# A change to a kernel

A Trainium2 kernel in raw Bass. Each change is traced through the code before it is run; then its result is given, and at the end why.

## The inputs

The reference program's inputs, by name, type and shape:

~~~text
x: float32 [32, 512, 640]
ctx_2048: float32 [32, 77, 1024]
L0_xattn_to_q_w: float32 [640, 640]
L0_xattn_to_k_w: float32 [1024, 640]
L0_xattn_to_v_w: float32 [1024, 640]
L0_xattn_to_k_object_w: float32 [1024, 640]
L0_xattn_to_v_object_w: float32 [1024, 640]
L0_xattn_to_k_others_w: float32 [1024, 640]
L0_xattn_to_v_others_w: float32 [1024, 640]
L0_xattn_to_k_ip_w: float32 [1024, 640]
L0_xattn_to_v_ip_w: float32 [1024, 640]
L0_xattn_to_out_w: float32 [640, 640]
L0_xattn_to_out_b: float32 [640]
~~~

## The kernel

This version passes the check below. Parts that the changes do not touch are left out, as marked.

~~~python
import concourse.bass as bass
from concourse import mybir
from contextlib import ExitStack
F32, F32R = mybir.dt.float32, mybir.dt.float32r
ALU = mybir.AluOpType
ACT = mybir.ActivationFunctionType
AX = mybir.AxisListType
B, S, C = 32, 512, 640
N_TXT, CA = 77, 1024
HD = 32
P = 128
CC = C // P
KC = CA // P
QT = S // P
HG = P // HD
GK = HG * N_TXT
SQ = 32
KB = -(-N_TXT // SQ)
ROW = (HG - 1) * N_TXT + KB * SQ + 1
MOVES = KB * (P // SQ)
CQ = C // (P // SQ)
SCALE = HD ** -0.5
TOK = B * N_TXT
HALF = C // 2
DMA = 16
TB = 256
BLOCKS = -(-TOK // TB)
LAST = TOK - (BLOCKS - 1) * TB
HEAD = 2
PAIRS = (BLOCKS - 1 - HEAD) // 2
TAIL = range(HEAD + 2 * PAIRS, BLOCKS)
WSLOTS = 8
CSLOTS = 4
CTILES = TB // P
def orders(*steps):
    return [[(word[0], int(word[1:] or 0)) for word in step.split()] for step in steps]
TENSOR = orders("S0 S1 S2 S3 Q0 Q1 Q2 Q3 Q4 V O0",
                "S0 S1 S2 S3 Q0 Q1 Q2 Q3 Q4 O1 V O2",
                "S0 S1 S2 S3 Q0 Q1 Q2 Q3 Q4 O3 V O4",
                "S0 S1 S2 S3 Q0 Q1 Q2 Q3 Q4 O5 V O6",
                "S0 S1 S2 S3 O7 Q0 Q1 Q2 Q3 Q4 V")
SCALAR = orders("S0 S1 S2 S3 Q V",
                "S0 S1 S2 S3 Q V",
                "S0 S1 S2 S3 Q V",
                "S0 S1 S2 S3 Q X0 X1 X2 V",
                "S0 X3 X4 S1 S2 S3 Q V")
VECTOR = orders("M0 M1 M2 M3 R0 R1 T0 R2 T1 R3 T2 T3 Q V",
                "M0 M1 M2 M3 O0 R0 R1 T0 R2 T1 R3 T2 T3 Q Y0 Y1 O1 V",
                "M0 M1 M2 M3 O2 R0 R1 T0 R2 T1 R3 T2 T3 Q Y2 Y3 O3 V",
                "M0 M1 M2 M3 O4 Y4 R0 R1 T0 R2 T1 R3 T2 T3 Q O5 V",
                "M0 M1 M2 M3 O6 R0 R1 T0 R2 T1 R3 T2 T3 O7 Q V")
POOL = orders("N0 N1 N2 N3",
              "N0 N1 N2 N3 B0",
              "N0 N1 N2 N3 B1 B2",
              "N0 N1 N2 N3 X0 X1 X2 B3",
              "N0 N1 N2 X3 X4 N3")
HALVES = 2 * QT
CREDIT = 16
def tokens_of(j):
    return LAST if isinstance(j, int) and j == BLOCKS - 1 else TB
def blocks(eng, body):
    for j in range(HEAD):
        body(j, j % 2)
    with eng.Fori(0, PAIRS) as i:
        for half in range(2):
            body(2 * i + (HEAD + half), (HEAD + half) % 2)
    for j in TAIL:
        body(j, j % 2)
def cross_attention(nc, x, ctx, wq, wk, wv, wo, bias, out):
    k_scratch = nc.dram_tensor("k_scratch", (2, C, TOK), F32, kind="Internal").ap()
    v_scratch = nc.dram_tensor("v_scratch", (TOK, C), F32, kind="Internal").ap()
    with ExitStack() as stack:
        def sbuf(name, shape, dtype=F32):
            return stack.enter_context(nc.sbuf_tensor(name, shape, dtype))
# ... lines 75 to 80 left out
        x_loaded = stack.enter_context(nc.semaphore("x_loaded"))
# ... lines 82 to 85 left out
def project_context(nc, ctx, wq, wk, wv, wo, kept, k_scratch, v_scratch, x_v, x_loaded):
    with ExitStack() as stack:
        def sbuf(name, shape, dtype=F32):
            return stack.enter_context(nc.sbuf_tensor(name, shape, dtype))
        def sem(name):
            return stack.enter_context(nc.semaphore(name))
# ... lines 92 to 99 left out
        bank = [stack.enter_context(nc.psum_tensor(f"p1_bank{i}", [P, 512], F32)) for i in range(6)]
# ... lines 101 to 112 left out
        WK_CHUNKS, WKV_CHUNKS = KC, 2 * KC
        def loads_by(n):
            return sum(P // SQ if chunks[i][0] is wq else 1 for i in range(n % WSLOTS, n + 1, WSLOTS))
        def splits_at(j, m):
            if not isinstance(j, int) or j >= HEAD:
                return range(0)
            n0, n1 = [(WK_CHUNKS, WKV_CHUNKS), (WKV_CHUNKS, len(chunks))][j]
            each = -(-(n1 - n0) // CC)
            return range(n0 + m * each, min(n0 + (m + 1) * each, n1))
        TU = KC // 2
        VU = CTILES * 2
        def tiles_of(tokens):
            return [(t0, min(P, tokens - t0)) for t0 in range(0, tokens, P)]
        def v_units(tokens):
            return [(t0, rows, hf) for t0, rows in tiles_of(tokens) for hf in range(2)]
        block = stack.enter_context(nc.Block())
        @block.sync
        def _(sp):
            def load_block(j, parity):
                for i, (t0, rows) in enumerate(tiles_of(tokens_of(j))):
                    slot = parity * CTILES + i
                    if not isinstance(j, int) or j >= 2:
                        sp.wait_ge(t_done, TU * (j - 1))
                    sp.dma_start(ctx_raw[0:rows, slot, :], ctx[bass.ds(j * TB + t0, rows), :])\
                      .then_inc(c_loaded[slot], DMA)
            load_block(0, 0)
            for n, (dram, _, k) in enumerate(chunks):
                if n >= WSLOTS:
                    sp.wait_ge(w_split, n - WSLOTS + 1)
                if dram is wq:
                    for i in range(P // SQ):
                        r = i * CQ + k * SQ
                        sp.dma_start(stage[i * SQ:(i + 1) * SQ, n % WSLOTS, :], dram[r:r + SQ, :])\
                          .then_inc(w_loaded[n % WSLOTS], DMA)
                else:
                    sp.dma_start(stage[:, n % WSLOTS, :], dram[k * P:(k + 1) * P, :])\
                      .then_inc(w_loaded[n % WSLOTS], DMA)
                if n == KC - 1:
                    load_block(1, 1)
                if n == 2 * KC + 1:
                    load_block(2, 0)
            load_block(3, 1)
            sp.wait_ge(w_split, len(chunks))
            for i in range(P // SQ):
                sp.dma_start(kept["x_raw"][i * SQ:(i + 1) * SQ, 0, :, :], x_v[0][i]).then_inc(x_loaded, DMA)
            with sp.Fori(0, PAIRS - 1) as i:
                for half in range(2):
                    load_block(2 * i + (4 + half), half)
            for j in TAIL:
                load_block(j, j % 2)
        @block.gpsimd
        def _(pool):
            nc.gpsimd.memset(ident[:, :], 0.0).then_inc(id_zero, 1)
            pool.wait_ge(id_zero, 1)
            nc.gpsimd.affine_select(out=ident[:, :], in_=ident[:, :], compare_op=ALU.not_equal, fill=1.0,
                                    base=0, pattern=[[-1, P]], channel_multiplier=1).then_inc(id_ready, 1)
            def store(j, parity):
                tokens = tokens_of(j)
                for m in range(CC):
                    slot = (parity * CC + m) % 2
                    pool.wait_ge(k_split, CC * j + m + 1)
                    pool.dma_start(k_scratch[:, m * P:(m + 1) * P, bass.ds(j * TB, tokens)].rearrange("s p t -> p s t"),
                                   k_out[:, slot, :, 0:tokens]).then_inc(k_stored[slot], DMA)
                for u, (t0, rows, hf) in enumerate(v_units(tokens)):
                    pool.wait_ge(v_copied, VU * j + u + 1)
                    pool.dma_start(v_scratch[bass.ds(j * TB + t0, rows), hf * HALF:(hf + 1) * HALF],
                                   v_out[0:rows, u % 2, :]).then_inc(v_stored[u % 2], DMA)
            blocks(pool, store)
            for i in range(2):
                pool.wait_ge(k_stored[i], DMA * (CC * BLOCKS // 2))
                pool.wait_ge(v_stored[i], DMA * (VU * BLOCKS // 2))
        @block.scalar
        def _(act):
            def split_weights(which):
                for n in which:
                    _, dst, k = chunks[n]
                    act.wait_ge(w_loaded[n % WSLOTS], DMA * loads_by(n))
                    nc.scalar.activation(dst[:, 0, k, :], stage[:, n % WSLOTS, :], ACT.Copy).then_inc(w_high, 1)
            def context_high(j, parity, u):
                tokens = tokens_of(j)
                if not isinstance(j, int) or j >= 2:
                    act.wait_ge(v_done, VU * (j - 1))
                act.wait_ge(t_done, TU * j + u + 1)
                nc.scalar.activation(ctx_t[parity][:, 0, 2 * u:2 * u + 2, 0:tokens],
                                     t_bank[u % 2][:, 0:2 * tokens].rearrange("p (k t) -> p k t", k=2),
                                     ACT.Copy).then_inc(t_high, 1)
            def keys_high(j, parity, m):
                slot, tokens = (parity * CC + m) % 2, tokens_of(j)
                act.wait_ge(k_done, CC * j + m + 1)
                if not (isinstance(j, int) and CC * j + m < 2):
                    act.wait_ge(k_stored[slot], DMA // 2 * (CC * j + m - slot))
                nc.scalar.activation(k_out[:, slot, 0, 0:tokens].bitcast(F32R), k_bank[slot][:, 0:tokens],
                                     ACT.Copy, scale=SCALE).then_inc(k_high, 1)
            def values(j):
                for u, (_, rows, _) in enumerate(v_units(tokens_of(j))):
                    act.wait_ge(v_done, VU * j + u + 1)
                    if not (isinstance(j, int) and j == 0 and u < 2):
                        act.wait_ge(v_stored[u % 2], DMA * (VU // 2 * j + u // 2))
                    nc.scalar.activation(v_out[0:rows, u % 2, :], v_bank[u % 2][0:rows, 0:HALF],
                                         ACT.Copy).then_inc(v_copied, 1)
            for u in range(TU):
                context_high(0, 0, u)
            split_weights(range(WK_CHUNKS))
            def body(j, parity):
                for m in range(CC):
                    keys_high(j, parity, m)
                    if m < TU and not (isinstance(j, int) and j == BLOCKS - 1):
                        context_high(j + 1, 1 - parity, m)
                    split_weights(splits_at(j, m))
                values(j)
            blocks(act, body)
        @block.vector
        def _(dve):
            def split_weights(which):
                for n in which:
                    _, dst, k = chunks[n]
                    dve.wait_ge(w_high, n + 1)
                    nc.vector.tensor_tensor(dst[:, 1, k, :], stage[:, n % WSLOTS, :], dst[:, 0, k, :].bitcast(F32),
                                            ALU.subtract).then_inc(w_split, 1)
            def context_low(j, parity, u):
                tokens = tokens_of(j)
                dve.wait_ge(t_high, TU * j + u + 1)
                nc.vector.tensor_tensor(ctx_t[parity][:, 1, 2 * u:2 * u + 2, 0:tokens],
                                        t_bank[u % 2][:, 0:2 * tokens].rearrange("p (k t) -> p k t", k=2),
                                        ctx_t[parity][:, 0, 2 * u:2 * u + 2, 0:tokens].bitcast(F32),
                                        ALU.subtract).then_inc(t_split, 1)
            def keys_low(j, parity, m):
                slot, tokens = (parity * CC + m) % 2, tokens_of(j)
                dve.wait_ge(k_high, CC * j + m + 1)
                nc.vector.scalar_tensor_tensor(out=k_out[:, slot, 1, 0:tokens], in0=k_bank[slot][:, 0:tokens],
                                               scalar=SCALE, in1=k_out[:, slot, 0, 0:tokens], op0=ALU.mult,
                                               op1=ALU.subtract).then_inc(k_split, 1)
            for u in range(TU):
                context_low(0, 0, u)
            split_weights(range(WK_CHUNKS))
            def body(j, parity):
                for m in range(CC):
                    keys_low(j, parity, m)
                    if m < TU and not (isinstance(j, int) and j == BLOCKS - 1):
                        context_low(j + 1, 1 - parity, m)
                    split_weights(splits_at(j, m))
            blocks(dve, body)
        @block.tensor
        def _(pe):
            def transposes(j, parity, u):
                tokens = tokens_of(j)
                if not isinstance(j, int) or TU * j + u >= 2:
                    pe.wait_ge(t_split, TU * j + u - 1)
                for i, (t0, rows) in enumerate(tiles_of(tokens)):
                    slot = parity * CTILES + i
                    if u == 0:
                        pe.wait_ge(c_loaded[slot], DMA // 2 * (j - parity) + DMA)
                    for k in range(2):
                        last = nc.tensor.transpose(t_bank[u % 2][:, k * tokens + t0:k * tokens + t0 + rows],
                                                   ctx_raw[0:rows, slot, (2 * u + k) * P:(2 * u + k + 1) * P],
                                                   ident[0:rows, 0:rows])
                last.then_inc(t_done, 1)
            def keys(j, parity, m):
                slot, tokens = (parity * CC + m) % 2, tokens_of(j)
                if not (isinstance(j, int) and CC * j + m < 2):
                    pe.wait_ge(k_split, CC * j + m - 1)
                n = 0
                for k in range(KC):
                    if m == 0 and isinstance(j, int) and j == 0:
                        pe.wait_ge(w_split, k + 1)
                    if m == 0 and k % 2 == 0:
                        pe.wait_ge(t_split, TU * j + k // 2 + 1)
                    for a, b in ((0, 0), (1, 0), (0, 1)):
                        last = nc.tensor.matmul(k_bank[slot][:, 0:tokens], wk_s[:, a, k, m * P:(m + 1) * P],
                                                ctx_t[parity][:, b, k, 0:tokens], start=n == 0, stop=n == 3 * KC - 1)
                        n += 1
                last.then_inc(k_done, 1)
            def values(j, parity):
                if isinstance(j, int) and j == 0:
                    pe.wait_ge(w_split, WKV_CHUNKS)
                for u, (t0, rows, hf) in enumerate(v_units(tokens_of(j))):
                    if not (isinstance(j, int) and j == 0 and u < 2):
                        pe.wait_ge(v_copied, VU * j + u - 1)
                    n = 0
                    for k in range(KC):
                        for a, b in ((0, 0), (1, 0), (0, 1)):
                            last = nc.tensor.matmul(v_bank[u % 2][0:rows, 0:HALF], ctx_t[parity][:, a, k, t0:t0 + rows],
                                                    wv_s[:, b, k, hf * HALF:(hf + 1) * HALF], start=n == 0,
                                                    stop=n == 3 * KC - 1)
                            n += 1
                    last.then_inc(v_done, 1)
            pe.wait_ge(id_ready, 1)
            for u in range(TU):
                transposes(0, 0, u)
            def body(j, parity):
                for m in range(CC):
                    keys(j, parity, m)
                    if m < TU and not (isinstance(j, int) and j == BLOCKS - 1):
                        transposes(j + 1, 1 - parity, m)
                values(j, parity)
            blocks(pe, body)
def attend(nc, x_v, x_rows, bias, out, kept, k_scratch, v_scratch, x_loaded):
    with ExitStack() as stack:
        def sbuf(name, shape, dtype=F32):
            return stack.enter_context(nc.sbuf_tensor(name, shape, dtype))
        def sem(name):
            return stack.enter_context(nc.semaphore(name))
        x_raw, wq_s, wo_s = kept["x_raw"], kept["wq"], kept["wo"]
        bias_all = sbuf("bias_all", [P, C])
        x_blocks = x_raw[:, 0, :, :]
        x_turned = x_raw[:, 1, :, :].rearrange("p n c -> p (n c)").rearrange("p (c s) -> p c s", s=S)
        x_bias = sbuf("x_bias", [P, 2, QT, C])
        x_t = sbuf("x_t", [P, 2, CC, S], F32R)
        q_t = [sbuf(f"q_t{i}", [P, 2, S], F32R) for i in range(2)]
        k_diag = sbuf("k_diag", [P, 2, CC, GK], F32R)
        v_sb = sbuf("v_sb", [N_TXT, CC, P])
        probs = sbuf("probs", [P, QT, ROW])
        turned = [sbuf(f"turned{i}", [P, KB, HG, QT, SQ]) for i in range(2)]
        probs_t = sbuf("probs_t", [KB * SQ, P // SQ, HG, P])
        negmax = sbuf("negmax", [P, 2, QT, HG])
        sums = sbuf("sums", [P, 2, QT, HG])
        rsum = sbuf("rsum", [P, 2, QT, HG])
        o_t = [sbuf(f"o_t{i}", [P, 2, CC, S], F32R) for i in range(2)]
        bank = [stack.enter_context(nc.psum_tensor(f"p2_bank{i}", [P, 512], F32)) for i in range(8)]
        s_bank, q_bank, pv_bank, fill_bank = bank[0:4], bank[4], bank[5], bank[6:8]
        bias_loaded, diag_zero = sem("bias_loaded"), sem("diag_zero")
        k_loaded = [sem(f"k_loaded{i}") for i in range(CC)]
        v_loaded = [sem(f"v_loaded{i}") for i in range(CC)]
        s_done, max_ready, exp_done = sem("s_done"), sem("max_ready"), sem("exp_done")
        rsum_ready, probs_ready = sem("rsum_ready"), sem("probs_ready")
        probs_zero, probs_turned, pv_done = sem("probs_zero"), sem("probs_turned"), sem("pv_done")
        probs_moved = [sem(f"probs_moved{i}") for i in range(2)]
        q_done, q_high, q_ready = sem("q_done"), sem("q_high"), sem("q_ready")
        ot_high, ot_ready = sem("ot_high"), sem("ot_ready")
        xt_turned, xt_high, xt_ready = sem("xt_turned"), sem("xt_high"), sem("xt_ready")
        out_done, out_added = sem("out_done"), sem("out_added")
        x_bias_ready = sem("x_bias_ready")
        x_bias_loaded = [sem(f"x_bias_loaded{i}") for i in range(2)]
        out_stored = [sem(f"out_stored{i}") for i in range(2)]
        out_v = out.rearrange("b (t p) c -> b t p c", p=P)
        def heads_of(t):
            return probs[:, t, 0:GK].rearrange("p (h k) -> p h k", k=N_TXT)
        def tiles_of(columns):
            return columns.rearrange("p (t i q) -> p t i q", t=QT, q=SQ)
        def rows_of(columns):
            return columns.rearrange("p (i t q) -> p t i q", t=QT, q=SQ)
        def squares_of(t):
            whole = probs[:, t, :]
            return bass.AP(whole.tensor, whole.offset, [whole.ap[0], [N_TXT, HG], [SQ, KB], [1, SQ]])
        TILES = CC * QT
        def batches(eng, body):
            body(0, 0, True, False)
            with eng.Fori(0, (B - 2) // 2) as i:
                for half in range(2):
                    body(2 * i + (1 + half), (1 + half) % 2, False, False)
            body(B - 1, (B - 1) % 2, False, True)
        def steps(order, b, parity, first, last):
            for g in range(CC):
                for kind, k in order[g]:
                    left_out = (kind == "O" and first or kind in "XY" and last
                                or kind == "V" and first and g == 0
                                or kind == "Q" and last and g == CC - 1)
                    if not left_out:
                        yield g, (parity + g) % 2, kind, k
        def before(b, g):
            return (b, g - 1) if g > 0 else (b - 1, CC - 1)
        def after(b, g):
            return (b, g + 1) if g < CC - 1 else (b + 1, 0)
        block = stack.enter_context(nc.Block())
        @block.sync
        def _(sp):
            def load_x(b):
                sp.wait_ge(xt_turned, CC * b)
                for i in range(P // SQ):
                    sp.dma_start(x_blocks[i * SQ:(i + 1) * SQ, :, :], x_v[b][i]).then_inc(x_loaded, DMA)
            def load_x_bias(b, parity):
                sp.wait_ge(out_stored[parity], DMA * QT // 2 * (b - parity) + CREDIT)
                sp.dma_start(x_bias[:, parity, :, :], x_rows[b]).then_inc(x_bias_loaded[parity], DMA)
            def load_k(b, g):
                for h in range(HG):
                    r = g * P + h * HD
                    sp.dma_start(k_diag[h * HD:(h + 1) * HD, :, g, h * N_TXT:(h + 1) * N_TXT].bitcast(F32),
                                 k_scratch[:, r:r + HD, bass.ds(b * N_TXT, N_TXT)].rearrange("s p t -> p s t"))\
                      .then_inc(k_loaded[g], DMA)
            def load_v(b, g):
                sp.dma_start(v_sb[:, g, :], v_scratch[bass.ds(b * N_TXT, N_TXT), g * P:(g + 1) * P])\
                  .then_inc(v_loaded[g], DMA)
            def store_out(b, parity, t):
                sp.wait_ge(out_added, HALVES * b + 2 * t + 2 + CREDIT)
                sp.dma_start(out_v[b][t], x_bias[:, parity, t, :]).then_inc(out_stored[parity], DMA)
            def move_probs(b, g, slot):
                n = CC * b + g
                sp.wait_ge(probs_turned, QT * (n + 1))
                if not (isinstance(n, int) and n == 0):
                    sp.wait_ge(pv_done, n)
                for i in range(P // SQ):
                    for kb in range(KB):
                        sp.dma_start(probs_t[kb * SQ:(kb + 1) * SQ, i, :, :].rearrange("p h c -> p (h c)"),
                                     turned[slot][i * SQ:(i + 1) * SQ, kb, :, :, :].rearrange("p h t q -> p (h t q)"))\
                          .then_inc(probs_moved[slot], DMA)
            sp.dma_start(bias_all[:, :], bias.rearrange("(a n) -> a n", a=1).broadcast_to([P, C]))\
              .then_inc(bias_loaded, DMA)
            load_x(1)
            for g in range(CC):
                sp.wait_ge(diag_zero, g + 1)
                load_k(0, g)
                load_v(0, g)
            def body(b, parity, first, last):
                n = CC * b
                for g in range(CC):
                    if not first:
                        for kind, k in TENSOR[g - 1] if g > 0 else ():
                            if kind == "O" and k % 2 == 1:
                                store_out(b - 1, 1 - parity, k // 2)
                    if not last:
                        if not (first and g < 2):
                            sp.wait_ge(pv_done, n + g - 1)
                            if g < 2:
                                load_v(b, g + CC - 2)
                            else:
                                load_v(b + 1, g - 2)
                        sp.wait_ge(s_done, TILES * b + QT * (g + 1))
                        load_k(b + 1, g)
                    elif g < 2:
                        sp.wait_ge(pv_done, n + g - 1)
                        load_v(b, g + CC - 2)
                    if g == 1:
                        load_x_bias(b, parity)
                    if g == 4 and not (isinstance(b, int) and b + 2 >= B):
                        load_x(b + 2)
                    move_probs(b, g, (parity + g) % 2)
                if not first:
                    store_out(b - 1, 1 - parity, QT - 1)
            body(0, 0, True, False)
            with sp.Fori(0, (B - 4) // 2) as i:
                for half in range(2):
                    body(2 * i + (1 + half), (1 + half) % 2, False, False)
# ... lines 445 to 448 left out
            for i in range(2):
                sp.wait_ge(out_stored[i], DMA * QT * B // 2 + CREDIT)
        @block.gpsimd
        def _(pool):
            for g in range(CC):
                nc.gpsimd.memset(k_diag[:, :, g, :].bitcast(F32), 0.0).then_inc(diag_zero, 1)
            nc.gpsimd.memset(probs[:, :, GK:ROW], 0.0).then_inc(probs_zero, 1)
            pool.sem_inc(out_stored[0], CREDIT)
            pool.sem_inc(out_stored[1], CREDIT)
            pool.wait_ge(bias_loaded, DMA)
            def add_bias(b, parity, t):
                pool.wait_ge(x_bias_loaded[parity], DMA // 2 * (b - parity) + DMA)
                nc.gpsimd.tensor_tensor(x_bias[:, parity, t, :], x_bias[:, parity, t, :], bias_all[:, :],
                                        ALU.add).then_inc(x_bias_ready, 1)
            def xt_low_part(b, c):
                pool.wait_ge(xt_high, CC * b + c + 1)
                nc.gpsimd.tensor_tensor(x_t[:, 1, c, :], x_turned[:, c, :], x_t[:, 0, c, :].bitcast(F32),
                                        ALU.subtract).then_inc(xt_ready, 1)
            def normalise(b, g, slot, t):
                pool.wait_ge(rsum_ready, TILES * b + QT * g + t + 1)
                nc.gpsimd.tensor_tensor(heads_of(t), heads_of(t),
                                        rsum[:, slot, t, :].unsqueeze(2).to_broadcast([P, HG, N_TXT]),
                                        ALU.mult).then_inc(probs_ready, 1)
            for c in range(CC):
                xt_low_part(0, c)
            def body(b, parity, first, last):
                for g, slot, kind, k in steps(POOL, b, parity, first, last):
                    if kind == "N":
                        normalise(b, g, slot, k)
                    elif kind == "B":
                        add_bias(b, parity, k)
                    elif kind == "X":
                        xt_low_part(b + 1, k)
            batches(pool, body)
        @block.scalar
        def _(act):
            def exps(b, g, slot, t):
                act.wait_ge(max_ready, TILES * b + QT * g + t + 1)
                if not (isinstance(b, int) and CC * b + g == 0):
                    act.wait_ge(probs_turned, TILES * b + QT * (g - 1) + t + 1)
                for h in range(HG):
                    last = nc.scalar.activation(heads_of(t)[:, h, :], s_bank[t][:, h * N_TXT:(h + 1) * N_TXT],
                                                ACT.Exp, bias=negmax[:, slot, t, h:h + 1],
                                                accum_out=sums[:, slot, t, h:h + 1])
                last.then_inc(exp_done, 1)
            def q_high_part(n, slot):
                act.wait_ge(q_done, n + 1)
                nc.scalar.activation(tiles_of(q_t[slot][:, 0, :]), rows_of(q_bank[:, :]), ACT.Copy).then_inc(q_high, 1)
            def ot_high_part(b, g, parity):
                act.wait_ge(pv_done, CC * b + g + 1)
                nc.scalar.activation(o_t[parity][:, 0, g, :], pv_bank[:, :], ACT.Copy).then_inc(ot_high, 1)
            def xt_high_part(b, c):
                act.wait_ge(xt_turned, CC * b + c + 1)
                if not (isinstance(b, int) and b == 0):
                    act.wait_ge(q_done, CC * b)
                nc.scalar.activation(x_t[:, 0, c, :], x_turned[:, c, :], ACT.Copy).then_inc(xt_high, 1)
            for c in range(CC):
                xt_high_part(0, c)
            q_high_part(0, 0)
            def body(b, parity, first, last):
                for g, slot, kind, k in steps(SCALAR, b, parity, first, last):
                    if kind == "S":
                        exps(b, g, slot, k)
                    elif kind == "Q":
                        q_high_part(CC * b + g + 1, 1 - slot)
                    elif kind == "V":
                        ot_high_part(*before(b, g), parity if g > 0 else 1 - parity)
                    elif kind == "X":
                        xt_high_part(b + 1, k)
            batches(act, body)
            ot_high_part(B - 1, CC - 1, (B - 1) % 2)
        @block.vector
        def _(dve):
            def maxima(b, g, slot, t):
                dve.wait_ge(s_done, TILES * b + QT * g + t + 1)
                nc.vector.tensor_reduce(negmax[:, slot, t, :],
                                        s_bank[t][:, 0:GK].rearrange("p (h k) -> p h k", k=N_TXT),
                                        AX.X, ALU.max, negate=True).then_inc(max_ready, 1)
            def reciprocals(b, g, slot, t):
                dve.wait_ge(exp_done, TILES * b + QT * g + t + 1)
                nc.vector.reciprocal(rsum[:, slot, t, :], sums[:, slot, t, :]).then_inc(rsum_ready, 1)
            def turn_probs(b, g, slot, t):
                n = CC * b + g
                if isinstance(n, int) and n == 0 and t == 0:
                    dve.wait_ge(probs_zero, 1)
                dve.wait_ge(probs_ready, TILES * b + QT * g + t + 1)
                if t == 0 and not (isinstance(n, int) and n < 2):
                    dve.wait_ge(probs_moved[slot], DMA * MOVES // 2 * (n - slot))
                nc.vector.transpose(turned[slot][:, :, :, t, :].rearrange("p k h q -> p h k q"),
                                    squares_of(t)).then_inc(probs_turned, 1)
            def q_low_part(n, slot):
                dve.wait_ge(q_high, n + 1)
                nc.vector.tensor_tensor(tiles_of(q_t[slot][:, 1, :]), rows_of(q_bank[:, :]),
                                        tiles_of(q_t[slot][:, 0, :].bitcast(F32)), ALU.subtract).then_inc(q_ready, 1)
            def ot_low_part(b, g, parity):
                dve.wait_ge(ot_high, CC * b + g + 1)
                nc.vector.tensor_tensor(o_t[parity][:, 1, g, :], pv_bank[:, :], o_t[parity][:, 0, g, :].bitcast(F32),
                                        ALU.subtract).then_inc(ot_ready, 1)
            def turn_x(b, c):
                if c == 0:
                    dve.wait_ge(x_loaded, DMA * (P // SQ) * (b + 1))
                nc.vector.transpose(x_turned[:, c, :].rearrange("p (n q) -> p n q", q=SQ),
                                    x_blocks[:, :, c * SQ:(c + 1) * SQ]).then_inc(xt_turned, 1)
            def add_output(b, k, parity, from_bank):
                t, hf = k // 2, k % 2
                dve.wait_ge(out_done, HALVES * b + k + 1)
                dve.wait_ge(x_bias_ready, QT * b + t + 1)
                tile = x_bias[:, parity, t, hf * HALF:(hf + 1) * HALF]
                nc.vector.tensor_tensor(tile, from_bank[:, 0:HALF], tile, ALU.add).then_inc(out_added, 1)
            dve.sem_inc(out_added, CREDIT)
            for c in range(CC):
                turn_x(0, c)
            q_low_part(0, 0)
            def body(b, parity, first, last):
                for g, slot, kind, k in steps(VECTOR, b, parity, first, last):
                    if kind == "M":
                        maxima(b, g, slot, k)
                    elif kind == "R":
                        reciprocals(b, g, slot, k)
                    elif kind == "T":
                        turn_probs(b, g, slot, k)
                    elif kind == "Q":
                        q_low_part(CC * b + g + 1, 1 - slot)
                    elif kind == "V":
                        ot_low_part(*before(b, g), parity if g > 0 else 1 - parity)
                    elif kind == "Y":
                        turn_x(b + 1, k)
                    elif kind == "O":
                        add_output(b - 1, k, 1 - parity, fill_bank[k % 2])
            batches(dve, body)
            ot_low_part(B - 1, CC - 1, (B - 1) % 2)
            for k in range(HALVES):
                add_output(B - 1, k, (B - 1) % 2, fill_bank[k % 2])
        @block.tensor
        def _(pe):
            PASSES = ((0, 0), (1, 0), (0, 1))
            def project_q(b, g, c):
                if g == 0:
                    pe.wait_ge(xt_ready, CC * b + c + 1)
                if c == 0 and not (isinstance(b, int) and CC * b + g == 0):
                    pe.wait_ge(q_ready, CC * b + g)
                for i, (w, a) in enumerate(PASSES):
                    last = nc.tensor.matmul(q_bank[:, :], wq_s[:, w, c, g * P:(g + 1) * P], x_t[:, a, c, :],
                                            start=c == 0 and i == 0, stop=c == CC - 1 and i == 2)
                if c == CC - 1:
                    last.then_inc(q_done, 1)
            def scores(b, g, slot, t):
                if t == 0:
                    pe.wait_ge(q_ready, CC * b + g + 1)
                    pe.wait_ge(k_loaded[g], HG * DMA * (b + 1))
                if not (isinstance(b, int) and CC * b + g == 0):
                    pe.wait_ge(exp_done, TILES * b + QT * (g - 1) + t + 1)
                for i, (q, k) in enumerate(PASSES):
                    last = nc.tensor.matmul(s_bank[t][:, 0:GK], q_t[slot][:, q, t * P:(t + 1) * P],
                                            k_diag[:, k, g, :], start=i == 0, stop=i == 2)
                last.then_inc(s_done, 1)
            def sum_values(b, g, slot):
                n = CC * b + g
                pe.wait_ge(v_loaded[g], DMA * (b + 1))
                if not (isinstance(b, int) and n == 0):
                    pe.wait_ge(ot_ready, n)
                pe.wait_ge(probs_moved[slot], DMA * MOVES // 2 * (n - slot) + DMA * MOVES)
                for h in range(HG):
                    last = nc.tensor.matmul(pv_bank[h * HD:(h + 1) * HD, :], v_sb[:, g, h * HD:(h + 1) * HD],
                                            probs_t[0:N_TXT, :, h, :], start=True, stop=True)
                last.then_inc(pv_done, 1)
            def project_out(b, k, parity, to_bank):
                t, hf = k // 2, k % 2
                for c in range(CC):
                    if k == 0 and c in (0, CC - 1):
                        pe.wait_ge(ot_ready, CC * b + (CC - 1 if c == 0 else CC))
                    for i, (o, w) in enumerate(PASSES):
                        last = nc.tensor.matmul(to_bank[:, 0:HALF], o_t[parity][:, o, c, t * P:(t + 1) * P],
                                                wo_s[:, w, c, hf * HALF:(hf + 1) * HALF],
                                                start=c == 0 and i == 0, stop=c == CC - 1 and i == 2)
                last.then_inc(out_done, 1)
            for c in range(CC):
                project_q(0, 0, c)
            def body(b, parity, first, last):
                for g, slot, kind, k in steps(TENSOR, b, parity, first, last):
                    if kind == "S":
                        scores(b, g, slot, k)
                    elif kind == "Q":
                        project_q(*after(b, g), k)
                    elif kind == "V":
                        sum_values(*before(b, g), 1 - slot)
                    elif kind == "O":
                        if k >= 2:
                            pe.wait_ge(out_added, HALVES * (b - 1) + k - 1 + CREDIT)
                        else:
                            pe.wait_ge(out_added, HALVES * (b - 1) + CREDIT)
                        project_out(b - 1, k, 1 - parity, fill_bank[k % 2])
            batches(pe, body)
            last_slot = (CC * B - 1) % 2
            sum_values(B - 1, CC - 1, last_slot)
            for k in range(HALVES):
                if k >= 2:
                    pe.wait_ge(out_added, HALVES * (B - 1) + k - 1 + CREDIT)
                else:
                    pe.wait_ge(out_added, HALVES * (B - 1) + CREDIT)
                project_out(B - 1, k, (B - 1) % 2, fill_bank[k % 2])
_INS = ["x", "ctx_2048", "L0_xattn_to_q_w", "L0_xattn_to_k_w", "L0_xattn_to_v_w", "L0_xattn_to_out_w",
        "L0_xattn_to_out_b"]
def kernel(**inputs):
# ... lines 653 to 658 left out
    x, ctx, wq, wk, wv, wo, bias = (
        nc.dram_tensor(f"in_{n}", arrays[f"in_{n}"].shape, F32, kind="ExternalInput").ap() for n in _INS)
    out = nc.dram_tensor("out", (B, S, C), F32, kind="ExternalOutput").ap()
# ... lines 662 to 665 left out
~~~

## The check

Each version is built for the chip and then run in the instruction-level simulator with its race detector on. The run must end, and the outputs must be finite and agree with the reference within bounds. A version can fail by a data race, a semaphore race, a deadlock, NaN or inf, wrong values, a read of memory that it has not written, or a refusal by the build. The simulator fills memory that was never written with NaN and refuses most reads of bytes that still belong to an earlier tile.

## Change 1, to the kernel above

~~~diff
--- before.py
+++ after.py
@@ -16,8 +16,8 @@
 GK = HG * N_TXT
 SQ = 32
 KB = -(-N_TXT // SQ)
+REST = N_TXT - (KB - 1) * SQ
 ROW = (HG - 1) * N_TXT + KB * SQ + 1
-MOVES = KB * (P // SQ)
 CQ = C // (P // SQ)
 SCALE = HD ** -0.5
 TOK = B * N_TXT
@@ -34,26 +34,26 @@
 CTILES = TB // P
 def orders(*steps):
     return [[(word[0], int(word[1:] or 0)) for word in step.split()] for step in steps]
-TENSOR = orders("S0 S1 S2 S3 Q0 Q1 Q2 Q3 Q4 V O0",
-                "S0 S1 S2 S3 Q0 Q1 Q2 Q3 Q4 O1 V O2",
-                "S0 S1 S2 S3 Q0 Q1 Q2 Q3 Q4 O3 V O4",
-                "S0 S1 S2 S3 Q0 Q1 Q2 Q3 Q4 O5 V O6",
-                "S0 S1 S2 S3 O7 Q0 Q1 Q2 Q3 Q4 V")
-SCALAR = orders("S0 S1 S2 S3 Q V",
-                "S0 S1 S2 S3 Q V",
-                "S0 S1 S2 S3 Q V",
-                "S0 S1 S2 S3 Q X0 X1 X2 V",
-                "S0 X3 X4 S1 S2 S3 Q V")
-VECTOR = orders("M0 M1 M2 M3 R0 R1 T0 R2 T1 R3 T2 T3 Q V",
-                "M0 M1 M2 M3 O0 R0 R1 T0 R2 T1 R3 T2 T3 Q Y0 Y1 O1 V",
-                "M0 M1 M2 M3 O2 R0 R1 T0 R2 T1 R3 T2 T3 Q Y2 Y3 O3 V",
-                "M0 M1 M2 M3 O4 Y4 R0 R1 T0 R2 T1 R3 T2 T3 Q O5 V",
-                "M0 M1 M2 M3 O6 R0 R1 T0 R2 T1 R3 T2 T3 O7 Q V")
+TENSOR = orders("V Q0 Q1 S0 S1 S2 S3 Q2 Q3 Q4",
+                "V Q0 Q1 S0 S1 S2 S3 Q2 Q3 Q4 O0 O1",
+                "V Q0 Q1 S0 S1 S2 S3 Q2 Q3 Q4 O2 O3",
+                "V Q0 Q1 S0 S1 S2 S3 Q2 Q3 Q4 O4 O5",
+                "V O6 S0 S1 S2 S3 O7 Q0 Q1 Q2 Q3 Q4")
+SCALAR = orders("V S0 S1 S2 S3 Q",
+                "V S0 S1 S2 S3 Q",
+                "V S0 S1 S2 S3 Q",
+                "V S0 S1 S2 S3 Q X0 X1 X2",
+                "V X3 X4 S0 S1 S2 S3 Q")
+VECTOR = orders("V M0 M1 M2 M3 R0 R1 T0 R2 T1 R3 T2 T3 Q",
+                "V M0 M1 M2 M3 R0 R1 T0 R2 T1 R3 T2 T3 Q Y0 Y1 O0 O1",
+                "V M0 M1 M2 M3 R0 R1 T0 R2 T1 R3 T2 T3 Q Y2 Y3 O2 O3",
+                "V M0 M1 M2 M3 Y4 R0 R1 T0 R2 T1 R3 T2 T3 Q O4 O5",
+                "V M0 M1 M2 M3 O6 R0 R1 T0 R2 T1 R3 T2 T3 O7 Q")
 POOL = orders("N0 N1 N2 N3",
               "N0 N1 N2 N3 B0",
               "N0 N1 N2 N3 B1 B2",
-              "N0 N1 N2 N3 X0 X1 X2 B3",
-              "N0 N1 N2 X3 X4 N3")
+              "N0 N1 N2 N3 B3 X0 X1 X2",
+              "X3 X4 N0 N1 N2 N3")
 HALVES = 2 * QT
 CREDIT = 16
 def tokens_of(j):
@@ -320,23 +320,23 @@
         x_t = sbuf("x_t", [P, 2, CC, S], F32R)
         q_t = [sbuf(f"q_t{i}", [P, 2, S], F32R) for i in range(2)]
         k_diag = sbuf("k_diag", [P, 2, CC, GK], F32R)
-        v_sb = sbuf("v_sb", [N_TXT, CC, P])
+        v_sb = [sbuf(f"v_sb{i}", [P, KB, C]) for i in range(2)]
         probs = sbuf("probs", [P, QT, ROW])
         turned = [sbuf(f"turned{i}", [P, KB, HG, QT, SQ]) for i in range(2)]
-        probs_t = sbuf("probs_t", [KB * SQ, P // SQ, HG, P])
         negmax = sbuf("negmax", [P, 2, QT, HG])
         sums = sbuf("sums", [P, 2, QT, HG])
         rsum = sbuf("rsum", [P, 2, QT, HG])
         o_t = [sbuf(f"o_t{i}", [P, 2, CC, S], F32R) for i in range(2)]
-        bank = [stack.enter_context(nc.psum_tensor(f"p2_bank{i}", [P, 512], F32)) for i in range(8)]
-        s_bank, q_bank, pv_bank, fill_bank = bank[0:4], bank[4], bank[5], bank[6:8]
+        bank = [stack.enter_context(nc.psum_tensor(f"p2_bank{i}", [P, 512], F32)) for i in range(3)]
+        four = stack.enter_context(nc.psum_tensor("p2_four", [P, QT, 512], F32))
+        s_bank, pv_bank = [four[:, t, :] for t in range(QT)], four[:, :, 512 - P:512]
+        q_bank, fill_bank = bank[0], bank[1:3]
         bias_loaded, diag_zero = sem("bias_loaded"), sem("diag_zero")
         k_loaded = [sem(f"k_loaded{i}") for i in range(CC)]
-        v_loaded = [sem(f"v_loaded{i}") for i in range(CC)]
+        v_loaded = [sem(f"v_loaded{i}") for i in range(2)]
         s_done, max_ready, exp_done = sem("s_done"), sem("max_ready"), sem("exp_done")
         rsum_ready, probs_ready = sem("rsum_ready"), sem("probs_ready")
         probs_zero, probs_turned, pv_done = sem("probs_zero"), sem("probs_turned"), sem("pv_done")
-        probs_moved = [sem(f"probs_moved{i}") for i in range(2)]
         q_done, q_high, q_ready = sem("q_done"), sem("q_high"), sem("q_ready")
         ot_high, ot_ready = sem("ot_high"), sem("ot_ready")
         xt_turned, xt_high, xt_ready = sem("xt_turned"), sem("xt_high"), sem("xt_ready")
@@ -351,6 +351,8 @@
             return columns.rearrange("p (t i q) -> p t i q", t=QT, q=SQ)
         def rows_of(columns):
             return columns.rearrange("p (i t q) -> p t i q", t=QT, q=SQ)
+        def blocks_of(columns):
+            return columns.rearrange("p (i c) -> p i c", c=P)
         def squares_of(t):
             whole = probs[:, t, :]
             return bass.AP(whole.tensor, whole.offset, [whole.ap[0], [N_TXT, HG], [SQ, KB], [1, SQ]])
@@ -365,12 +367,12 @@
             for g in range(CC):
                 for kind, k in order[g]:
                     left_out = (kind == "O" and first or kind in "XY" and last
-                                or kind == "V" and first and g == 0
+                                or kind == "V" and first and g < 2
                                 or kind == "Q" and last and g == CC - 1)
                     if not left_out:
                         yield g, (parity + g) % 2, kind, k
         def before(b, g):
-            return (b, g - 1) if g > 0 else (b - 1, CC - 1)
+            return (b, g - 2) if g > 1 else (b - 1, CC - 2 + g)
         def after(b, g):
             return (b, g + 1) if g < CC - 1 else (b + 1, 0)
         block = stack.enter_context(nc.Block())
@@ -389,29 +391,25 @@
                     sp.dma_start(k_diag[h * HD:(h + 1) * HD, :, g, h * N_TXT:(h + 1) * N_TXT].bitcast(F32),
                                  k_scratch[:, r:r + HD, bass.ds(b * N_TXT, N_TXT)].rearrange("s p t -> p s t"))\
                       .then_inc(k_loaded[g], DMA)
-            def load_v(b, g):
-                sp.dma_start(v_sb[:, g, :], v_scratch[bass.ds(b * N_TXT, N_TXT), g * P:(g + 1) * P])\
-                  .then_inc(v_loaded[g], DMA)
+            def load_v(b, parity):
+                r = b * N_TXT
+                for i in range(P // SQ):
+                    rows = slice(i * SQ, (i + 1) * SQ)
+                    sp.dma_start(v_sb[parity][rows, 0:KB - 1, :],
+                                 v_scratch[bass.ds(r, (KB - 1) * SQ), :].rearrange("(k p) c -> p k c", p=SQ))\
+                      .then_inc(v_loaded[parity], DMA)
+                    sp.dma_start(v_sb[parity][i * SQ:i * SQ + REST, KB - 1, :],
+                                 v_scratch[bass.ds(r + (KB - 1) * SQ, REST), :]).then_inc(v_loaded[parity], DMA)
             def store_out(b, parity, t):
                 sp.wait_ge(out_added, HALVES * b + 2 * t + 2 + CREDIT)
                 sp.dma_start(out_v[b][t], x_bias[:, parity, t, :]).then_inc(out_stored[parity], DMA)
-            def move_probs(b, g, slot):
-                n = CC * b + g
-                sp.wait_ge(probs_turned, QT * (n + 1))
-                if not (isinstance(n, int) and n == 0):
-                    sp.wait_ge(pv_done, n)
-                for i in range(P // SQ):
-                    for kb in range(KB):
-                        sp.dma_start(probs_t[kb * SQ:(kb + 1) * SQ, i, :, :].rearrange("p h c -> p (h c)"),
-                                     turned[slot][i * SQ:(i + 1) * SQ, kb, :, :, :].rearrange("p h t q -> p (h t q)"))\
-                          .then_inc(probs_moved[slot], DMA)
             sp.dma_start(bias_all[:, :], bias.rearrange("(a n) -> a n", a=1).broadcast_to([P, C]))\
               .then_inc(bias_loaded, DMA)
             load_x(1)
             for g in range(CC):
                 sp.wait_ge(diag_zero, g + 1)
                 load_k(0, g)
-                load_v(0, g)
+            load_v(0, 0)
             def body(b, parity, first, last):
                 n = CC * b
                 for g in range(CC):
@@ -420,22 +418,16 @@
                             if kind == "O" and k % 2 == 1:
                                 store_out(b - 1, 1 - parity, k // 2)
                     if not last:
-                        if not (first and g < 2):
-                            sp.wait_ge(pv_done, n + g - 1)
-                            if g < 2:
-                                load_v(b, g + CC - 2)
-                            else:
-                                load_v(b + 1, g - 2)
+                        if g == 2:
+                            if not first:
+                                sp.wait_ge(pv_done, n)
+                            load_v(b + 1, 1 - parity)
                         sp.wait_ge(s_done, TILES * b + QT * (g + 1))
                         load_k(b + 1, g)
-                    elif g < 2:
-                        sp.wait_ge(pv_done, n + g - 1)
-                        load_v(b, g + CC - 2)
                     if g == 1:
                         load_x_bias(b, parity)
                     if g == 4 and not (isinstance(b, int) and b + 2 >= B):
                         load_x(b + 2)
-                    move_probs(b, g, (parity + g) % 2)
                 if not first:
                     store_out(b - 1, 1 - parity, QT - 1)
             body(0, 0, True, False)
@@ -496,7 +488,7 @@
                 nc.scalar.activation(tiles_of(q_t[slot][:, 0, :]), rows_of(q_bank[:, :]), ACT.Copy).then_inc(q_high, 1)
             def ot_high_part(b, g, parity):
                 act.wait_ge(pv_done, CC * b + g + 1)
-                nc.scalar.activation(o_t[parity][:, 0, g, :], pv_bank[:, :], ACT.Copy).then_inc(ot_high, 1)
+                nc.scalar.activation(blocks_of(o_t[parity][:, 0, g, :]), pv_bank, ACT.Copy).then_inc(ot_high, 1)
             def xt_high_part(b, c):
                 act.wait_ge(xt_turned, CC * b + c + 1)
                 if not (isinstance(b, int) and b == 0):
@@ -512,11 +504,12 @@
                     elif kind == "Q":
                         q_high_part(CC * b + g + 1, 1 - slot)
                     elif kind == "V":
-                        ot_high_part(*before(b, g), parity if g > 0 else 1 - parity)
+                        ot_high_part(*before(b, g), parity if g > 1 else 1 - parity)
                     elif kind == "X":
                         xt_high_part(b + 1, k)
             batches(act, body)
-            ot_high_part(B - 1, CC - 1, (B - 1) % 2)
+            for g in (CC - 2, CC - 1):
+                ot_high_part(B - 1, g, (B - 1) % 2)
         @block.vector
         def _(dve):
             def maxima(b, g, slot, t):
@@ -533,7 +526,7 @@
                     dve.wait_ge(probs_zero, 1)
                 dve.wait_ge(probs_ready, TILES * b + QT * g + t + 1)
                 if t == 0 and not (isinstance(n, int) and n < 2):
-                    dve.wait_ge(probs_moved[slot], DMA * MOVES // 2 * (n - slot))
+                    dve.wait_ge(pv_done, n - 1)
                 nc.vector.transpose(turned[slot][:, :, :, t, :].rearrange("p k h q -> p h k q"),
                                     squares_of(t)).then_inc(probs_turned, 1)
             def q_low_part(n, slot):
@@ -542,7 +535,8 @@
                                         tiles_of(q_t[slot][:, 0, :].bitcast(F32)), ALU.subtract).then_inc(q_ready, 1)
             def ot_low_part(b, g, parity):
                 dve.wait_ge(ot_high, CC * b + g + 1)
-                nc.vector.tensor_tensor(o_t[parity][:, 1, g, :], pv_bank[:, :], o_t[parity][:, 0, g, :].bitcast(F32),
+                nc.vector.tensor_tensor(blocks_of(o_t[parity][:, 1, g, :]), pv_bank,
+                                        blocks_of(o_t[parity][:, 0, g, :].bitcast(F32)),
                                         ALU.subtract).then_inc(ot_ready, 1)
             def turn_x(b, c):
                 if c == 0:
@@ -570,13 +564,14 @@
                     elif kind == "Q":
                         q_low_part(CC * b + g + 1, 1 - slot)
                     elif kind == "V":
-                        ot_low_part(*before(b, g), parity if g > 0 else 1 - parity)
+                        ot_low_part(*before(b, g), parity if g > 1 else 1 - parity)
                     elif kind == "Y":
                         turn_x(b + 1, k)
                     elif kind == "O":
                         add_output(b - 1, k, 1 - parity, fill_bank[k % 2])
             batches(dve, body)
-            ot_low_part(B - 1, CC - 1, (B - 1) % 2)
+            for g in (CC - 2, CC - 1):
+                ot_low_part(B - 1, g, (B - 1) % 2)
             for k in range(HALVES):
                 add_output(B - 1, k, (B - 1) % 2, fill_bank[k % 2])
         @block.tensor
@@ -598,19 +593,29 @@
                     pe.wait_ge(k_loaded[g], HG * DMA * (b + 1))
                 if not (isinstance(b, int) and CC * b + g == 0):
                     pe.wait_ge(exp_done, TILES * b + QT * (g - 1) + t + 1)
+                if t == 0 and not (isinstance(b, int) and CC * b + g < 2):
+                    pe.wait_ge(ot_ready, CC * b + g - 1)
                 for i, (q, k) in enumerate(PASSES):
                     last = nc.tensor.matmul(s_bank[t][:, 0:GK], q_t[slot][:, q, t * P:(t + 1) * P],
                                             k_diag[:, k, g, :], start=i == 0, stop=i == 2)
                 last.then_inc(s_done, 1)
-            def sum_values(b, g, slot):
+            def sum_values(b, g, slot, parity):
                 n = CC * b + g
-                pe.wait_ge(v_loaded[g], DMA * (b + 1))
+                if g == 0:
+                    pe.wait_ge(v_loaded[parity], DMA * (P // SQ) * (b - parity) + DMA * 2 * (P // SQ))
                 if not (isinstance(b, int) and n == 0):
                     pe.wait_ge(ot_ready, n)
-                pe.wait_ge(probs_moved[slot], DMA * MOVES // 2 * (n - slot) + DMA * MOVES)
-                for h in range(HG):
-                    last = nc.tensor.matmul(pv_bank[h * HD:(h + 1) * HD, :], v_sb[:, g, h * HD:(h + 1) * HD],
-                                            probs_t[0:N_TXT, :, h, :], start=True, stop=True)
+                pe.wait_ge(probs_turned, QT * (n + 1))
+                pe.wait_ge(exp_done, TILES * b + QT * (g + 1))
+                for k in range(KB):
+                    rows = min(SQ, N_TXT - k * SQ)
+                    for h in range(HG):
+                        for i in range(P // SQ):
+                            r = i * SQ
+                            last = nc.tensor.matmul(pv_bank[h * HD:(h + 1) * HD, i, :],
+                                                    v_sb[parity][r:r + rows, k, g * P + h * HD:g * P + (h + 1) * HD],
+                                                    turned[slot][r:r + rows, k, h, :, :].rearrange("p t q -> p (t q)"),
+                                                    start=k == 0, stop=k == KB - 1)
                 last.then_inc(pv_done, 1)
             def project_out(b, k, parity, to_bank):
                 t, hf = k // 2, k % 2
@@ -631,7 +636,7 @@
                     elif kind == "Q":
                         project_q(*after(b, g), k)
                     elif kind == "V":
-                        sum_values(*before(b, g), 1 - slot)
+                        sum_values(*before(b, g), slot, parity if g > 1 else 1 - parity)
                     elif kind == "O":
                         if k >= 2:
                             pe.wait_ge(out_added, HALVES * (b - 1) + k - 1 + CREDIT)
@@ -639,8 +644,8 @@
                             pe.wait_ge(out_added, HALVES * (b - 1) + CREDIT)
                         project_out(b - 1, k, 1 - parity, fill_bank[k % 2])
             batches(pe, body)
-            last_slot = (CC * B - 1) % 2
-            sum_values(B - 1, CC - 1, last_slot)
+            for g in (CC - 2, CC - 1):
+                sum_values(B - 1, g, (CC * (B - 1) + g) % 2, (B - 1) % 2)
             for k in range(HALVES):
                 if k >= 2:
                     pe.wait_ge(out_added, HALVES * (B - 1) + k - 1 + CREDIT)
~~~

### Trace

1. Inventory of the diff.
 - Constants: `REST = 13` is added and `MOVES` removed.
 - Order tables: V moves to the front, Q0 Q1 before S, and O, B and X shift.
 - SBUF: `v_sb` becomes two [128, 3, 640] tiles and `probs_t` goes.
 - PSUM: three single banks, plus `four` [128, 4, 512]. `pv_bank` is columns 384:512 of each score bank.
 - Semaphores: `v_loaded` is per parity and `probs_moved` goes.
 - `before` steps back two groups; V is left out for the first batch at g < 2.
 - Sync: new `load_v`, `move_probs` removed.
 - Scalar and Vector: blocked views of `o_t`, and tails over g = 3, 4. `turn_probs` waits on `pv_done`.
 - Tensor: `scores` gains an `ot_ready` wait. `sum_values` becomes 48 matmuls read from `turned`, with new waits.

2. Space. PSUM takes 3 + 4 = 7 banks of 8. SBUF per partition, in bytes: `x_raw` 20480, `wq` and `wo` 51200 (from their indexing), `bias_all` 2560, `x_bias` 20480, `x_t` 20480, `q_t` 8192, `k_diag` 12320, `v_sb` 15360, `probs` 5248, `turned` 12288, statistics 384, `o_t` 40960. The sum is 209952, against about 212992 usable. It fits if the unprinted `kept` allocations match their indexing; `cross_attention` is partly left out, so that part stays unseen.

3. Do the V loads cover what is read? For each i, rows 32i..32i+31 of k = 0, 1 come from one DMA, and rows 32i..32i+12 of k = 2 from another. The matmul reads `rows = min(SQ, N_TXT - k * SQ)` = 32, 32, 13 from `r = i * SQ`, so every byte read was loaded. One load adds 8 x 16 = 128. The wait is 64(b - parity) + 128: 128 for b = 0 and b = 1, 256 for b = 2. Exact.

4. Can a V load overwrite a tile still in use? At g = 2, `load_v(b + 1, 1 - parity)` follows `sp.wait_ge(pv_done, n)`, where n = 5b. That covers item (b-1, 4), the last reader of that parity. Closed.

5. `turned`: the transpose for item n waits `pv_done >= n - 1`, so item n-2, the previous user of the slot, is finished. Slot in `sum_values`: step n handles item n-2, with the same index modulo 2. Tail: (155 + 3) % 2 = 0 and (155 + 4) % 2 = 1, both right. The scratch columns `GK:ROW` are still zeroed before the first transpose.

6. Are the accumulation groups legal? `start=k == 0` opens 16 groups, and (h, i) writes quadrant h of bank i. The Trainium skill (PSUM) says that a starting matmul clears the bits of its bank and written quadrants, so no open group clears another's. Score groups are closed when V runs. Row tile i writes only bank i, so two row tiles do not meet in one bank. The operands' start partitions 0, 32, 64 and 96 are valid tile positions.

7. Deadlock? At step n TensorE runs V(n-2) first. ScalarE and VectorE also have V first, so `ot_ready` reaches n-1 before `scores(n)` needs it. `turn_probs(n)` needs `pv_done` n-1, supplied by that same leading V. `project_out` k = 0 sits at the end of g = 1, after V of (b-1, 4). O6 needs `out_added` 5 of its batch, which VectorE supplies at g = 3; O7 needs 6, likewise. VectorE's O6 follows M, and TensorE's O6 precedes S. X3 and X4 need Y4, which is at g = 3. No cycle appears.

8. Now the shared banks. Which accesses touch `four` around V(n-2) at step n? The earlier `scores(n-1)` filled columns 0:308 of all four banks. Their readers are `maxima` of n-1 on VectorE and `exps` of n-1 on ScalarE. V writes columns 384:512 of the same banks, in all four quadrants. The bytes are disjoint, but the Trainium skill (PSUM) states that TensorE writes against another engine's reads in one bank x quadrant collide even at disjoint columns.

9. What orders V after those reads? `sum_values` gets the item from `before`. First trip: batch 0, g = 2, item 0. Its waits are `v_loaded[0] >= 128`, `probs_turned >= 4` and `exp_done >= TILES * 0 + QT * (0 + 1)` = 4. No `ot_ready` wait applies at item 0. Exps of item 1 raise `exp_done` from 4 to 8, and 4 does not include them. Middle trip, b = 2, g = 3, n = 13, item 11: `exp_done >= 40 + 8` = 48 covers items 0 to 11, while item 12's exps take it to 52. Final tail, item 158: the wait is 636, while item 159's exps run to 640.

10. Does something earlier on TensorE's queue imply it? In step 1, S0..S3 of item 1 wait `exp_done` 1 to 4 and `q_ready >= 2`. Q2 Q3 Q4 follow without a wait, since `if g == 0` and `c == 0` guard the only two and `after(0, 1)` is g = 2. Then V(0) is at the head of step 2. VectorE's `q_ready` 2 comes after T3 of item 0, so `probs_turned >= 4` already holds when S starts and delays nothing. In later batches, O waits such as `out_added` for k = 2 (+1) are met by O0, added in the step before, and likewise say nothing about the current exps.

11. Could `ot_ready` close it in a middle trip? For item 11 it asks `ot_ready >= 11`, which VectorE posts at the head of step 12, before M and before item 12's exps. The line `pe.wait_ge(ot_ready, CC * b + g - 1)` in `scores` protects the opposite direction only. The gap stays open on every step from batch 0, g = 2.

12. Would they meet in time? After S3 of item 1 stand nine 512-column matmuls. Exps of item 1 are sixteen activations with pointer bias, each near (77 + 335)/1.2, about 343 ns by the Trainium skill (ScalarE), so about 5 us before overlap. Nine warm matmuls at the bf16 rate take about 2 us; the rate for F32R is not given there. Overlap is likely, and no semaphore orders the pair in any case.

13. Remaining places. The ScalarE and VectorE reads of `pv_bank` are ordered by `pv_done` and `ot_high`, and the next scores by `ot_ready`. The blocked views [128, 4, 128] match in shape. Column order (i, t, q) is unchanged, so the values would be right without the conflict.

14. Weighing: one fault stands, TensorE's V(n-2) writing the score banks while exps of n-1 read them, first at batch 0, g = 2. Space is tight but adds up, and waits and counts are otherwise sound. The forecast is a race reported as a PSUM bank conflict. The remaining doubt is whether the detector looks at banks or only at bytes.

Verdict before the run: it fails with a data race (chance of passing: 12 in 100).

### Result

The version failed with a data race.

~~~text
PsumBankConflict: PSUM bank conflict (core 0): PE WRITE(p2_four) and the earlier DVE READ(p2_four) both use PSUM bank 3, partitions 0-31, and nothing orders them: the earlier instruction is DVE instruction #136 and engine PE is only synchronized with DVE instructions through #135.
Prior Instruction I-4439 : DVE TensorReduce wait:S[s_done]>=5 out=[dt.float32@negmax_set+16:[[32, 128], [1, 4]]] in=[dt.float32@p2_four_set:[[2048, 128], [77, 4], [1, 77]]] op=AluOpType.max axis=AxisListType.X negate=True  update:S[max_ready]++1
Current Instruction I-5390 :  PE Matmult wait:S[exp_done]>=4 out=[dt.float32@p2_four_set+384:[[2048, 32], [1, 128]]] in=[dt.float32@turned0_set:[[1536, 32], [1, 128]], dt.float32@v_sb0_set:[[1920, 32], [1, 32]]] start_tensor_calc=True stop_tensor_calc=False tile_size=(32, 32) tile_position=(0, 0) 
~~~

## Trying a fix

Steps 8 and 9 found this: TensorE's item-0 matmul, `exp_done>=4`, against VectorE's item-1 maximum, `s_done>=5`, in PSUM bank 3. The repair must count item n+1's exps, which follow its maxima; item 159 has no successor and must still stop at 640.

~~~diff
--- before.py
+++ after.py
@@ -607,5 +607,6 @@
                     pe.wait_ge(ot_ready, n)
                 pe.wait_ge(probs_turned, QT * (n + 1))
-                pe.wait_ge(exp_done, TILES * b + QT * (g + 1))
+                ahead = 1 if isinstance(n, int) and n == CC * B - 1 else 2
+                pe.wait_ge(exp_done, TILES * b + QT * (g + ahead))
                 for k in range(KB):
                     rows = min(SQ, N_TXT - k * SQ)
~~~

Item 0 now waits for `exp_done` 8 and item 158 for 640, so both ScalarE's and VectorE's score reads precede the write. The new risk is a deadlock: exps of n-1 need scores of n-1 and transposes of n-2, and the latter need only `pv_done` n-3, all supplied before step n. Item 159 keeps 640. A second conflict could still have been hidden, but the other shared-bank reads are ordered by `ot_high` and `ot_ready`. Chance of passing: 86 in 100.

The patched version passed the check.

The run confirms that the wait orders the score reads before the value matmuls and that the counts end; the patched version was not run on a chip. The patch cures the fault, giving up overlap of item n's value matmuls with item n+1's exps. The forecast's "need only `pv_done` n-3" is false: `turn_probs` also waits on `probs_ready`.

## Why change 1 failed

The deciding rule is on the Trainium skill's PSUM page: two engines must not use one PSUM bank and 32-partition quadrant at once, even at disjoint columns. Before the change `pv_bank` was `bank[5]`, apart from `s_bank`, so `ot_ready` alone kept the value matmuls off its readers. By that page a chip would be harmed when the accesses overlap: `PSUM_COLLISION` and wrong reads.

The trace in hindsight. Steps 8 and 9 decided it: shared banks, and a wait that leaves the newest item out. The message's pair is the `maxima` read, which step 8 lists. Steps 9, 10, 12 and 14 follow only the exps, also unordered and cured by the same wait in the patched version.

Step 7 is false in "X3 and X4 need Y4": `CC * b + c + 1` with c = 3 is met by Y3, and only X4 needs Y4. Step 1 is false in "Q0 Q1 before S" for the last `TENSOR` row, which has them after O7. Neither alters the finding.

Step 2 took the unprinted `kept` sizes from their indexing, and step 12 had no F32R rate. The result settles step 14's doubt: the detector compares banks and partitions, not bytes alone.

To carry over. When a matmul output moves into spare columns of banks that other engines use, check that its waits cover every access of theirs to those banks in the quadrants it writes, including the accesses for the newest item, and not only the readers of its own data.
